# A change to a kernel

A Trainium2 kernel in raw Bass. Each change is traced through the code before it is run; then its result is given, and at the end why.

## The inputs

The reference program's inputs, by name, type and shape:

~~~text
dense_ctx: float32 [1024, 16]
ids: int32 [1024, 39]
tbl_0: float32 [125000, 16]
tbl_1: float32 [1000, 16]
tbl_2: float32 [1250, 16]
tbl_3: float32 [1000, 16]
tbl_4: float32 [1000, 16]
tbl_5: float32 [1000, 16]
tbl_6: float32 [125000, 16]
tbl_7: float32 [1000, 16]
tbl_8: float32 [125000, 16]
tbl_9: float32 [1250, 16]
tbl_10: float32 [12500, 16]
tbl_11: float32 [1000, 16]
tbl_12: float32 [12500, 16]
tbl_13: float32 [125000, 16]
tbl_14: float32 [125000, 16]
tbl_15: float32 [1250, 16]
tbl_16: float32 [1000, 16]
tbl_17: float32 [12500, 16]
tbl_18: float32 [1250, 16]
tbl_19: float32 [12500, 16]
tbl_20: float32 [12500, 16]
tbl_21: float32 [1000, 16]
tbl_22: float32 [1000, 16]
tbl_23: float32 [1250, 16]
tbl_24: float32 [1000, 16]
tbl_25: float32 [1000, 16]
tbl_26: float32 [1000, 16]
tbl_27: float32 [1000, 16]
tbl_28: float32 [1000, 16]
tbl_29: float32 [12500, 16]
tbl_30: float32 [125000, 16]
tbl_31: float32 [1000, 16]
tbl_32: float32 [125000, 16]
tbl_33: float32 [125000, 16]
tbl_34: float32 [1000, 16]
tbl_35: float32 [12500, 16]
tbl_36: float32 [1250, 16]
tbl_37: float32 [125000, 16]
tbl_38: float32 [125000, 16]
W_top1: float32 [272, 512]
b_top1: float32 [512]
W_top2: float32 [512, 256]
b_top2: float32 [256]
W_top3: float32 [256, 1]
L0_rec_w0: float32 [39, 39, 128]
L0_rec_w1: float32 [39, 64, 128]
L0_rec_w2: float32 [39, 64, 128]
L0_rec_b0: float32 [128]
L0_rec_b1: float32 [128]
L0_rec_b2: float32 [128]
~~~

## The kernel

This version passes the check below.

~~~python
from contextlib import ExitStack
import concourse.bass as bass
from concourse import mybir
P = 128
F32 = mybir.dt.float32
F32R = mybir.dt.float32r
I32 = mybir.dt.int32
ALU = mybir.AluOpType
ACT = mybir.ActivationFunctionType
AX = mybir.AxisListType
BATCH, FIELDS, DIM = 1024, 39, 16
SIZE = 128
HALF = SIZE // 2
DENSE, TOP1, TOP2 = 16, 512, 256
BT = P
NBT = BATCH // BT
DT = 4
COLS = DT * BT
TPB = DIM // DT
TILES = NBT * TPB
DELTAS = FIELDS // 2 + 1
REP0 = 3
ROWS0 = REP0 * FIELDS
CH0 = -(-DELTAS // REP0)
R, C = 8, 16
NI = -(-FIELDS // R)
NJ = HALF // C
CHK = NI * NJ
WIDTH = 4
GROUPS = (-(-CH0 // WIDTH), CHK // WIDTH, CHK // WIDTH)
PLACE0 = (0, GROUPS[0], GROUPS[0] + GROUPS[1])
PER_STEP = sum(GROUPS)
SPLIT = (1, 3)
NSPLIT = len(SPLIT)
LO_LAG = 1
RING = 4
PARTS = 2
LEAVE = 2
X0_SLOTS = 2
X0_SAVED = 4
SLICES = 2
assert PER_STEP % RING == 0 and NSPLIT % PARTS == 0 and CHK % WIDTH == 0 and NJ % WIDTH == 0
WHOLE_CHUNKS = [c for c in range(CHK) if c // WIDTH not in SPLIT]
SPLIT_CHUNKS = [c for c in range(CHK) if c // WIDTH in SPLIT]
def chunks_of(layer, g):
    return range(WIDTH * g, min(WIDTH * g + WIDTH, CH0 if layer == 0 else CHK))
def is_split(layer, g):
    return layer > 0 and g in SPLIT
def slot_of(layer, g):
    return (PLACE0[layer] + g) % RING
def layers_of(step):
    return [(layer, step - layer) for layer in range(3) if 0 <= step - layer < TILES]
def number_groups():
    t = {k: {} for k in ("number", "split", "whole_held", "split_held", "part_held", "slice", "slice_held")}
    slots, parts, slices, n = {}, [], [], 0
    for step in range(TILES + 2):
        for layer, _ in layers_of(step):
            for g in range(GROUPS[layer]):
                at, slot = (step, layer, g), slot_of(layer, g)
                t["number"][at], t["split"][at] = n, len(parts)
                if layer > 0:
                    t["slice"][at] = len(slices)
                    if len(slices) >= SLICES:
                        t["slice_held"][at] = slices[-SLICES]
                    slices.append(n)
                if slot in slots:
                    kind, number = slots[slot]
                    t[kind][at] = number
                slots[slot] = ("whole_held", n)
                if is_split(layer, g):
                    if len(parts) >= PARTS:
                        t["part_held"][at] = parts[-PARTS]
                    slots[slot] = ("split_held", len(parts))
                    parts.append(n)
                n += 1
    return t
TABLE = number_groups()
GROWTH = {k: TPB * (2 * NSPLIT if k in ("split", "split_held") else PER_STEP) for k in TABLE}
GROWTH["slice"] = TPB * 2 * NI
for _k in TABLE:
    for _s, _l, _g in TABLE["number"]:
        if 2 * TPB <= _s < TPB * (NBT - 1):
            _now, _then = TABLE[_k].get((_s, _l, _g)), TABLE[_k].get((_s - TPB, _l, _g))
            assert _now == (None if _then is None else _then + GROWTH[_k])
def known(i):
    return type(i) is int
def tile_exists(i, j, lag):
    return not known(i) or 0 <= TPB * i + j - lag < TILES
def look_up(table, i, j, layer, g=0):
    if known(i):
        return TABLE[table].get((TPB * i + j, layer, g))
    first = TABLE[table].get((2 * TPB + j, layer, g))
    return None if first is None else (i - 2) * GROWTH[table] + first
def turn(i, j, lag, slots):
    return i * (TPB // slots) + (j - lag) // slots
def build(nc, tables, ids, ident, w0a, w0b, w1, w2, w1s, w2s, biases, dense_t, wt1, wt1d, wt2, wt3, out):
    ctx = ExitStack()
    with ctx:
        def sb(name, shape, dt=F32):
            return ctx.enter_context(nc.sbuf_tensor(name, shape, dt))
        def pb(name, shape):
            return ctx.enter_context(nc.psum_tensor(name, shape, F32))
        def sem(name):
            return ctx.enter_context(nc.semaphore(name))
        id_sb = sb("id_sb", [P, P])
        w0_sb = sb("w0_sb", [ROWS0, CH0, SIZE])
        w1_sb = sb("w1_sb", [P, len(WHOLE_CHUNKS), SIZE])
        w2_sb = sb("w2_sb", [P, len(WHOLE_CHUNKS), SIZE])
        w_hi = sb("w_hi", [P, 2, len(SPLIT_CHUNKS), SIZE], F32R)
        w_lo = sb("w_lo", [P, 2, len(SPLIT_CHUNKS), SIZE], F32R)
        bias_sb = sb("bias_sb", [P, 9])
        dense_sb = sb("dense_sb", [DENSE, BATCH])
        wt1_sb = sb("wt1_sb", [P, 2, TOP1])
        wt1d_sb = sb("wt1d_sb", [DENSE, TOP1])
        wt2_sb = sb("wt2_sb", [P, TOP1 // P, TOP2])
        wt3_sb = sb("wt3_sb", [P, TOP2 // P])
        idx = sb("idx", [P, FIELDS], I32)
        gathered = sb("gathered", [P, FIELDS, DIM])
        emb = sb("emb", [P, DIM, ROWS0])
        x0 = sb("x0", [ROWS0, X0_SLOTS, COLS])
        x0_rot = sb("x0_rot", [ROWS0, CH0, COLS])
        x0_spread = [sb(f"x0_spread{layer}", [P, NI, COLS]) for layer in (1, 2)]
        x1 = sb("x1", [HALF, COLS])
        x2 = sb("x2", [P, COLS])
        x_spread = [sb(f"x{layer}_spread", [P, NJ, COLS]) for layer in (1, 2)]
        prod = sb("prod", [P, RING, WIDTH, COLS])
        hi = sb("hi", [P, PARTS, WIDTH, COLS], F32R)
        lo = sb("lo", [P, PARTS, WIDTH, COLS], F32R)
        flat = prod[:].rearrange("p r c n -> p (r c n)")
        n_split = len(SPLIT_CHUNKS) * SIZE
        stage = flat[:, 0:2 * n_split].rearrange("p (l c n) -> p l c n", l=2, n=SIZE)
        w0b_sb = flat[0:ROWS0, 2 * n_split:2 * n_split + CH0 * SIZE].rearrange("p (c n) -> p c n", n=SIZE)
        direct = sb("direct", [P, 4, COLS])
        direct2 = sb("direct2", [P, 2, COLS])
        part = sb("part", [P, 2, BT, TPB])
        pooled = sb("pooled", [P, 2, BT])
        h1 = sb("h1", [P, TOP1 // P, BT])
        h2 = sb("h2", [P, TOP2 // P, BT])
        y = sb("y", [1, BATCH])
        z = [pb(f"z{layer}", [SIZE, COLS]) for layer in range(3)]
        turned = pb("turned", [P, 2, COLS])
        top_ps = pb("top_ps", [P, TOP1 // P, BT])
        h1_ps = top_ps
        h2_ps = top_ps[:, 0:TOP2 // P, :]
        y_ps = top_ps[0:1, 0, :]
        x0_slice = pb("x0_slice", [P, SLICES, COLS])
        w0_landed = sem("w0_landed")
        w_landed = sem("w_landed")
        bias_landed = sem("bias_landed")
        id_landed = sem("id_landed")
        top_landed = sem("top_landed")
        stage_landed = sem("stage_landed")
        hi_weights = sem("hi_weights")
        w0_summed = sem("w0_summed")
        lo_weights = sem("lo_weights")
        idx_landed = sem("idx_landed")
        rot_free = sem("rot_free")
        spread_free = sem("spread_free")
        rows_free = sem("rows_free")
        ids_there = sem("ids_there")
        rows_gathered = sem("rows_gathered")
        emb_ready = sem("emb_ready")
        tile_turned = sem("tile_turned")
        x0_ready = sem("x0_ready")
        rot_landed = sem("rot_landed")
        spreads_landed = [sem(f"spreads{layer}_landed") for layer in (1, 2)]
        x0_saved = sem("x0_saved")
        x1_saved = sem("x1_saved")
        x2_saved = sem("x2_saved")
        group_made = sem("group_made")
        slice_made = sem("slice_made")
        hi_made = sem("hi_made")
        lo_made = sem("lo_made")
        group_used = sem("group_used")
        x1_ready = sem("x1_ready")
        x2_ready = sem("x2_ready")
        direct_ready = [sem(f"direct{layer}_ready") for layer in range(3)]
        direct_summed = sem("direct_summed")
        direct2_summed = sem("direct2_summed")
        pooled_ready = sem("pooled_ready")
        h1_done = sem("h1_done")
        h1_ready = sem("h1_ready")
        h2_done = sem("h2_done")
        h2_ready = sem("h2_ready")
        y_done = sem("y_done")
        y_ready = sem("y_ready")
        out_written = sem("out_written")
        x0_dram = nc.dram_tensor("x0_dram", (X0_SAVED, 2 * FIELDS, COLS), F32, kind="Internal")
        x1_dram = nc.dram_tensor("x1_dram", (2, HALF, COLS), F32, kind="Internal")
        x2_dram = nc.dram_tensor("x2_dram", (2, HALF, COLS), F32, kind="Internal")
        block = ctx.enter_context(nc.Block())
        @block.sync
        def _(sp):
            sp.dma_start(id_sb[:], ident).then_inc(id_landed, 16)
            sp.dma_start(bias_sb[:], biases).then_inc(bias_landed, 16)
            sp.dma_start(w0_sb[:], w0a).then_inc(w0_landed, 16)
            sp.dma_start(w0b_sb, w0b).then_inc(w0_landed, 16)
            sp.dma_start(stage[:, 0], w1s).then_inc(stage_landed, 16)
            sp.dma_start(stage[:, 1], w2s).then_inc(stage_landed, 16)
            sp.dma_start(w1_sb[:], w1).then_inc(w_landed, 16)
            sp.dma_start(w2_sb[:], w2).then_inc(w_landed, 16)
            for dst, src in ((dense_sb, dense_t), (wt1_sb, wt1), (wt1d_sb, wt1d), (wt2_sb, wt2), (wt3_sb, wt3)):
                sp.dma_start(dst[:], src).then_inc(top_landed, 16)
            def save_x0(i, j, lag):
                sp.wait_ge(x0_ready, TPB * i + j - lag + 1)
                sp.dma_start(x0_dram[(j - lag) % X0_SAVED],
                             x0[0:2 * FIELDS, (j - lag) % X0_SLOTS, :]).then_inc(x0_saved, 16)
            def rotate_x0(i, j, lag):
                sp.wait_ge(x0_saved, 16 * (TPB * i + j - lag + 1))
                for r in range(REP0):
                    src = bass.AP(x0_dram, ((j - lag) % X0_SAVED * 2 * FIELDS + r) * COLS,
                                  [[COLS, FIELDS], [REP0 * COLS, CH0], [1, COLS]])
                    sp.dma_start(x0_rot[r * FIELDS:(r + 1) * FIELDS, :, :], src).then_inc(rot_landed, 16)
            def save_half(i, j, lag, x, ready, dram, saved):
                sp.wait_ge(ready, TPB * i + j - lag + 1)
                sp.dma_start(dram[(j - lag) % 2], x).then_inc(saved, 16)
            def spread(i, j, lag, layer):
                dram, saved = ((x1_dram, x1_saved), (x2_dram, x2_saved))[layer - 1]
                landed = spreads_landed[layer - 1]
                src = bass.AP(x0_dram, (j - lag) % X0_SAVED * 2 * FIELDS * COLS,
                              [[0, C], [NI * COLS, R], [1, NI * COLS]])
                sp.dma_start(x0_spread[layer - 1][:].rearrange("p i n -> p (i n)"), src).then_inc(landed, 16)
                sp.wait_ge(saved, 16 * (TPB * i + j - lag + 1))
                src = bass.AP(dram, (j - lag) % 2 * HALF * COLS, [[NJ * COLS, C], [0, R], [1, NJ * COLS]])
                sp.dma_start(x_spread[layer - 1][:].rearrange("p j n -> p (j n)"), src).then_inc(landed, 16)
            def step(i, j):
                if tile_exists(i, j, 2):
                    if tile_exists(i, j, 3):
                        sp.wait_ge(group_made, look_up("number", i, j, 0 if tile_exists(i, j, 0) else
                                                       1 if tile_exists(i, j, 1) else 2))
                    spread(i, j, 2, 2)
                if tile_exists(i, j, -1):
                    save_x0(i, j, -1)
                    sp.wait_ge(group_made, look_up("number", i, j, 0) + GROUPS[0])
                    sp.sem_inc(rot_free, 1)
                    rotate_x0(i, j, -1)
                if tile_exists(i, j, 0):
                    save_half(i, j, 0, x1[:], x1_ready, x1_dram, x1_saved)
                    if tile_exists(i, j, 1):
                        sp.wait_ge(group_made, look_up("number", i, j, 1) + GROUPS[1])
                        sp.sem_inc(spread_free, 1)
                    spread(i, j, 0, 1)
                if tile_exists(i, j, 1):
                    save_half(i, j, 1, x2[HALF:P], x2_ready, x2_dram, x2_saved)
            save_x0(0, 0, 0)
            rotate_x0(0, 0, 0)
            for j in range(TPB):
                step(0, j)
            with sp.Fori(1, NBT - 1) as i:
                for j in range(TPB):
                    step(i, j)
            for j in range(TPB + 2):
                step(NBT - 1, j)
            sp.wait_ge(y_ready, NBT + 1)
            sp.dma_start(out.rearrange("b o -> o b"), y[:]).then_inc(out_written, 16)
            sp.wait_ge(out_written, 16)
        @block.gpsimd
        def _(pool):
            def gather(b):
                if not known(b) or b > 0:
                    pool.wait_ge(emb_ready, REP0 * b)
                    pool.sem_inc(rows_free, 1)
                pool.dma_start(idx[:], ids[b]).then_inc(idx_landed, 16)
                pool.wait_ge(idx_landed, 16 * (b + 1))
                pool.sem_inc(ids_there, 1)
                for f in range(FIELDS):
                    pool.indirect_dma_start(gathered[:, f, :], None, tables[f],
                                            bass.IndirectOffsetOnAxis(idx[:, f:f + 1], 0)
                                            ).then_inc(rows_gathered, 16)
            gather(0)
            with pool.Fori(1, NBT) as b:
                gather(b)
        @block.tensor
        def _(pe):
            def turn_tile(i, j, lag):
                q, bank = (j - lag) % TPB, (j - lag) % 2
                pe.wait_ge(emb_ready, REP0 * (turn(i, j, lag, TPB) + 1))
                if tile_exists(i, j, lag + 2):
                    pe.wait_ge(x0_ready, TPB * i + j - lag - 1)
                for d in range(DT):
                    mm = nc.tensor.transpose(turned[0:ROWS0, bank, d * BT:(d + 1) * BT],
                                             emb[:, q * DT + d, :], id_sb[:])
                mm.then_inc(tile_turned, 1)
            def interact(i, j, layer):
                t = TPB * i + j - layer
                if tile_exists(i, j, layer + 1):
                    pe.wait_ge(direct_ready[layer], t)
                    if layer < 2:
                        pe.wait_ge((x1_ready, x2_ready)[layer], t)
                w, rows = (w0_sb, w1_sb, w2_sb)[layer], ROWS0 if layer == 0 else P
                for g in range(GROUPS[layer]):
                    if is_split(layer, g):
                        part = SPLIT.index(g) % PARTS
                        for c in chunks_of(layer, g):
                            k, n = c % WIDTH, SPLIT_CHUNKS.index(c)
                            if k == 0:
                                pe.wait_ge(hi_made, look_up("split", i, j, layer, g) + 1)
                            nc.tensor.matmul(z[layer][:], w_lo[:, layer - 1, n, :], hi[:, part, k, :],
                                             start=False, stop=False)
                            nc.tensor.matmul(z[layer][:], w_hi[:, layer - 1, n, :], hi[:, part, k, :],
                                             start=False, stop=False)
                            if k == 0:
                                pe.wait_ge(lo_made, look_up("split", i, j, layer, g) + 1)
                            mm = nc.tensor.matmul(z[layer][:], w_hi[:, layer - 1, n, :], lo[:, part, k, :],
                                                  start=False, stop=False)
                    else:
                        pe.wait_ge(group_made, look_up("number", i, j, layer, g) + 1)
                        for c in chunks_of(layer, g):
                            n = c if layer == 0 else WHOLE_CHUNKS.index(c)
                            mm = nc.tensor.matmul(z[layer][:], w[0:rows, n, :],
                                                  prod[0:rows, slot_of(layer, g), c % WIDTH, :], start=(c == 0),
                                                  stop=(c == chunks_of(layer, GROUPS[layer] - 1)[-1]))
                    mm.then_inc(group_used, 1)
            def top1(b):
                pe.wait_ge(pooled_ready, 2 * (b + 1))
                pe.wait_ge(y_ready, b + 1)
                for m in range(TOP1 // P):
                    for k in range(2):
                        nc.tensor.matmul(h1_ps[:, m, :], wt1_sb[:, k, m * P:(m + 1) * P], pooled[:, k, :],
                                         start=(k == 0), stop=False)
                    mm = nc.tensor.matmul(h1_ps[:, m, :], wt1d_sb[:, m * P:(m + 1) * P],
                                          dense_sb[:, bass.ds(b * BT, BT)], start=False, stop=True)
                mm.then_inc(h1_done, 1)
            def top2(b):
                pe.wait_ge(h1_ready, 4 * (b + 1))
                for m in range(TOP2 // P):
                    for k in range(TOP1 // P):
                        mm = nc.tensor.matmul(h2_ps[:, m, :], wt2_sb[:, k, m * P:(m + 1) * P], h1[:, k, :],
                                              start=(k == 0), stop=(k == TOP1 // P - 1))
                mm.then_inc(h2_done, 1)
            def top3(b):
                pe.wait_ge(h2_ready, 2 * (b + 1))
                for k in range(TOP2 // P):
                    mm = nc.tensor.matmul(y_ps[:, 0:BT], wt3_sb[:, k:k + 1], h2[:, k, :],
                                          start=(k == 0), stop=(k == TOP2 // P - 1))
                mm.then_inc(y_done, 1)
            def step(i, j):
                top = (not known(i) or i > 0)
                if tile_exists(i, j, 0):
                    interact(i, j, 0)
                if tile_exists(i, j, -2):
                    turn_tile(i, j, -2)
                if top and j == 3:
                    top2(i - 1)
                if tile_exists(i, j, 1):
                    interact(i, j, 1)
                if top and j == 3:
                    top3(i - 1)
                if top and j == 2:
                    top1(i - 1)
                if tile_exists(i, j, 2):
                    interact(i, j, 2)
            pe.wait_ge(id_landed, 16)
            turn_tile(0, 0, 0)
            turn_tile(0, 1, 0)
            pe.wait_ge(w0_summed, 1)
            pe.wait_ge(lo_weights, 1)
            pe.wait_ge(w_landed, 32)
            pe.wait_ge(top_landed, 80)
            for j in range(TPB):
                step(0, j)
            with pe.Fori(1, NBT - 1) as i:
                for j in range(TPB):
                    step(i, j)
            for j in range(TPB + 2):
                if j < TPB:
                    step(NBT - 1, j)
                elif j == TPB:
                    interact(NBT - 1, j, 1)
                    interact(NBT - 1, j, 2)
                else:
                    interact(NBT - 1, j, 2)
            top1(NBT - 1)
            top2(NBT - 1)
            top3(NBT - 1)
        @block.vector
        def _(dve):
            def lo_part(i, j, layer, g):
                part = SPLIT.index(g) % PARTS
                dve.wait_ge(hi_made, look_up("split", i, j, layer, g) + 1)
                nc.vector.tensor_tensor(lo[:, part], prod[:, slot_of(layer, g)], hi[:, part],
                                        ALU.subtract).then_inc(lo_made, 1)
            def products(i, j, layer):
                lag = layer
                if layer == 0:
                    dve.wait_ge(rot_landed, 16 * REP0 * (TPB * i + j + 1))
                else:
                    dve.wait_ge(spreads_landed[layer - 1], 32 * (TPB * i + j - lag + 1))
                for g in range(GROUPS[layer]):
                    whole, split = look_up("whole_held", i, j, layer, g), look_up("split_held", i, j, layer, g)
                    if whole is not None:
                        dve.wait_ge(group_used, whole + 1)
                    if split is not None:
                        dve.wait_ge(lo_made, split + 1)
                    c0, n = chunks_of(layer, g)[0], len(chunks_of(layer, g))
                    if layer == 0:
                        rows = ROWS0
                        left, right = x0[:, j % X0_SLOTS:j % X0_SLOTS + 1, :], x0_rot[:, c0:c0 + n, :]
                    else:
                        rows = P
                        dve.wait_ge(slice_made, look_up("slice", i, j, layer, g) + 1)
                        bank = (NI * (layer - 1) + c0 // NJ) % SLICES
                        left = x0_slice[:, bank:bank + 1, :]
                        right = x_spread[layer - 1][:, c0 % NJ:c0 % NJ + n, :]
                    nc.vector.tensor_tensor(prod[0:rows, slot_of(layer, g), 0:n, :],
                                            left.to_broadcast([rows, n, COLS]), right,
                                            ALU.mult).then_inc(group_made, 1)
                    if is_split(layer, g - LO_LAG):
                        lo_part(i, j, layer, g - LO_LAG)
                    if layer == 2 and g == 1:
                        sums(i, j)
                for g in range(GROUPS[layer] - LO_LAG, GROUPS[layer]):
                    if is_split(layer, g):
                        lo_part(i, j, layer, g)
            def sum_direct(i, j):
                t = TPB * i + j - 2
                dve.wait_ge(direct_ready[0], t + 1)
                dve.wait_ge(direct_ready[1], t + 1)
                nc.vector.tensor_reduce(part[:, 0, :, (j - 2) % TPB],
                                        direct[:, (j - 2) % 4, :].rearrange("p (d b) -> p b d", d=DT),
                                        AX.X, ALU.add).then_inc(direct_summed, 1)
            def sum_direct2(i, j):
                t = TPB * i + j - 3
                dve.wait_ge(direct_ready[2], t + 1)
                nc.vector.tensor_reduce(part[:, 1, :, (j - 3) % TPB],
                                        direct2[:, (j - 3) % 2, :].rearrange("p (d b) -> p b d", d=DT),
                                        AX.X, ALU.add).then_inc(direct2_summed, 1)
            def pool_batch_tile(b, layer01):
                if layer01:
                    dve.wait_ge(direct_summed, TPB * (b + 1))
                else:
                    dve.wait_ge(direct2_summed, TPB * (b + 1))
                k = 0 if layer01 else 1
                nc.vector.tensor_reduce(pooled[:, k, :], part[:, k, :, :],
                                        AX.X, ALU.add).then_inc(pooled_ready, 1)
            def sums(i, j):
                top = not known(i) or i > 0
                if tile_exists(i, j, 2):
                    sum_direct(i, j)
                    if j == 1 and top:
                        pool_batch_tile(i - 1, True)
                if tile_exists(i, j, 3):
                    sum_direct2(i, j)
                    if j == 2 and top:
                        pool_batch_tile(i - 1, False)
            def step(i, j):
                for layer in range(3):
                    if tile_exists(i, j, layer):
                        products(i, j, layer)
            dve.wait_ge(w0_landed, 32)
            nc.vector.tensor_tensor(w0_sb[:], w0_sb[:], w0b_sb, ALU.add).then_inc(w0_summed, 1)
            dve.wait_ge(hi_weights, 1)
            nc.vector.tensor_tensor(w_lo[:], stage, w_hi[:], ALU.subtract).then_inc(lo_weights, 1)
            dve.wait_ge(lo_weights, 1)
            for j in range(TPB):
                step(0, j)
            with dve.Fori(1, NBT - 1) as i:
                for j in range(TPB):
                    step(i, j)
            for j in range(TPB):
                step(NBT - 1, j)
            last = NBT - 1
            step(last, TPB)
            step(last, TPB + 1)
            pool_batch_tile(last, True)
            sum_direct2(last, TPB + 2)
            pool_batch_tile(last, False)
        @block.scalar
        def _(act):
            def hi_part(i, j, layer, g):
                held = look_up("part_held", i, j, layer, g)
                act.wait_ge(group_made, look_up("number", i, j, layer, g) + 1)
                if held is not None:
                    act.wait_ge(group_used, held + 1)
                nc.scalar.copy(hi[:, SPLIT.index(g) % PARTS], prod[:, slot_of(layer, g)]).then_inc(hi_made, 1)
            def take_slice(i, j, layer, g):
                t = TPB * i + j - layer
                if g == 0:
                    act.wait_ge(spreads_landed[layer - 1], 32 * (t + 1))
                held = look_up("slice_held", i, j, layer, g)
                if held is not None:
                    act.wait_ge(group_made, held + 1)
                nc.scalar.copy(x0_slice[:, (NI * (layer - 1) + g) % SLICES, :],
                               x0_spread[layer - 1][:, g, :]).then_inc(slice_made, 1)
            def leave(i, j, layer):
                t, jt = TPB * i + j - layer, j - layer
                act.wait_ge(group_used, look_up("number", i, j, layer) + GROUPS[layer])
                zl, b = z[layer], bias_sb[:, layer:layer + 1]
                if layer == 2:
                    nc.scalar.activation(direct2[:, jt % 2, :], zl[:], ACT.Relu,
                                         bias=b).then_inc(direct_ready[2], 1)
                    return
                on = slice(0, HALF) if layer == 0 else slice(HALF, P)
                stay = slice(HALF, P) if layer == 0 else slice(0, HALF)
                x, ready, saved = ((x1, x1_ready, x1_saved), (x2, x2_ready, x2_saved))[layer]
                if tile_exists(i, j, layer + 1):
                    act.wait_ge(saved, 16 * t)
                nc.scalar.activation(x[on, :], zl[on, :], ACT.Relu,
                                     bias=b[on, :]).then_inc(ready, 1)
                nc.scalar.activation(direct[stay, jt % 4, :], zl[stay, :], ACT.Relu,
                                     bias=b[stay, :]).then_inc(direct_ready[layer], 1)
            def order_rows(b):
                act.wait_ge(rows_gathered, 16 * FIELDS * (b + 1))
                if not known(b) or b > 0:
                    act.wait_ge(tile_turned, TPB * b)
                for r in range(REP0):
                    nc.scalar.copy(emb[:, :, r * FIELDS:(r + 1) * FIELDS],
                                   gathered[:].rearrange("p f d -> p d f")).then_inc(emb_ready, 1)
            def take_x0(i, j, lag):
                t = TPB * i + j - lag
                act.wait_ge(tile_turned, t + 1)
                nc.scalar.copy(x0[:, (j - lag) % X0_SLOTS, :],
                               turned[0:ROWS0, (j - lag) % 2, :]).then_inc(x0_ready, 1)
            def relu_top(b, src, dst, chunks, done, ready, col):
                act.wait_ge(done, b + 1)
                for m in range(chunks):
                    nc.scalar.activation(dst[:, m, :], src[:, m, :], ACT.Relu,
                                         bias=bias_sb[:, col + m:col + m + 1]).then_inc(ready, 1)
            def relu_top1(b):
                relu_top(b, h1_ps, h1, TOP1 // P, h1_done, h1_ready, 3)
            def relu_top2(b):
                relu_top(b, h2_ps, h2, TOP2 // P, h2_done, h2_ready, 3 + TOP1 // P)
            def take_y(b):
                act.wait_ge(y_done, b + 1)
                nc.scalar.copy(y[:, bass.ds(b * BT, BT)], y_ps[:, 0:BT]).then_inc(y_ready, 1)
            def step(i, j):
                top = not known(i) or i > 0
                for layer in range(3):
                    for g in range(GROUPS[layer]):
                        after = (layer, g + 1) if g + 1 < GROUPS[layer] else (layer + 1, 0)
                        if 0 < after[0] < 3 and tile_exists(i, j, after[0]):
                            take_slice(i, j, *after)
                        if is_split(layer, g) and tile_exists(i, j, layer):
                            hi_part(i, j, layer, g)
                        place = PLACE0[layer] + g
                        if place == LEAVE:
                            if tile_exists(i, j, 3):
                                leave(i, j - 1, 2)
                        if place == PLACE0[1] + LEAVE:
                            if tile_exists(i, j, 0):
                                leave(i, j, 0)
                            if tile_exists(i, j, -2):
                                take_x0(i, j, -2)
                            if j == 1 and (not known(i) or i < NBT - 1):
                                order_rows(i + 1)
                            if top and j == 3:
                                relu_top2(i - 1)
                        if place == PLACE0[2] + LEAVE:
                            if tile_exists(i, j, 1):
                                leave(i, j, 1)
                            if top and j == 2:
                                relu_top1(i - 1)
                            if top and j == 3:
                                take_y(i - 1)
            act.sem_inc(y_ready, 1)
            act.wait_ge(stage_landed, 32)
            nc.scalar.copy(w_hi[:], stage).then_inc(hi_weights, 1)
            act.wait_ge(bias_landed, 16)
            order_rows(0)
            take_x0(0, 0, 0)
            take_x0(0, 1, 0)
            for j in range(TPB):
                step(0, j)
            with act.Fori(1, NBT - 1) as i:
                for j in range(TPB):
                    step(i, j)
            last = NBT - 1
            for j in range(TPB):
                step(last, j)
            step(last, TPB)
            step(last, TPB + 1)
            leave(last, TPB + 1, 2)
            relu_top1(last)
            relu_top2(last)
            take_y(last)
def kernel(**inputs):
    import numpy as np
    import concourse.bacc as bacc
    from concourse.bass_utils import run_bass_kernel_spmd
    given = {k: np.asarray(v) for k, v in inputs.items()}
    w0 = given["L0_rec_w0"]
    w0a = np.zeros((ROWS0, CH0, SIZE), w0.dtype)
    w0b = np.zeros((ROWS0, CH0, SIZE), w0.dtype)
    h = np.arange(FIELDS)
    for delta in range(DELTAS):
        rows, c = slice(delta % REP0 * FIELDS, (delta % REP0 + 1) * FIELDS), delta // REP0
        w0a[rows, c] = w0[h, (h + delta) % FIELDS]
        if delta:
            w0b[rows, c] = w0[(h + delta) % FIELDS, h]
    def spread_weights(w):
        padded = np.zeros((R * NI, HALF, SIZE), w.dtype)
        padded[:FIELDS] = w
        return padded.reshape(R, NI, C, NJ, SIZE).transpose(2, 0, 1, 3, 4).reshape(P, CHK, SIZE)
    def swap(w, axis):
        return np.concatenate([w.take(range(HALF, SIZE), axis), w.take(range(HALF), axis)], axis)
    def columns(v):
        return v.reshape(-1, P).T
    t1 = given["W_top1"]
    w1 = spread_weights(swap(given["L0_rec_w1"], 2))
    w2 = spread_weights(given["L0_rec_w2"])
    arrays = {
        "ids": given["ids"].reshape(NBT, BT, FIELDS),
        "ident": np.eye(P, dtype=np.float32),
        "w0a": w0a,
        "w0b": w0b,
        "w1": w1[:, WHOLE_CHUNKS],
        "w2": w2[:, WHOLE_CHUNKS],
        "w1s": w1[:, SPLIT_CHUNKS],
        "w2s": w2[:, SPLIT_CHUNKS],
        "biases": np.concatenate([columns(v) for v in (given["L0_rec_b0"], swap(given["L0_rec_b1"], 0),
                                                       given["L0_rec_b2"], given["b_top1"], given["b_top2"])], 1),
        "dense_t": given["dense_ctx"].T,
        "wt1": np.stack([np.concatenate([t1[HALF:2 * HALF], t1[:HALF]]), t1[P:2 * P]], 1),
        "wt1d": t1[2 * P:],
        "wt2": given["W_top2"].reshape(TOP1 // P, P, TOP2).transpose(1, 0, 2),
        "wt3": given["W_top3"].reshape(TOP2 // P, P).T,
    }
    for f in range(FIELDS):
        arrays[f"tbl_{f}"] = given[f"tbl_{f}"]
    arrays = {k: np.ascontiguousarray(v) for k, v in arrays.items()}
    nc = bacc.Bacc("TRN2", target_bir_lowering=False, num_devices=1)
    aps = {k: nc.dram_tensor(k, v.shape, mybir.dt.from_np(v.dtype), kind="ExternalInput").ap()
           for k, v in arrays.items()}
    out = nc.dram_tensor("out", (BATCH, 1), F32, kind="ExternalOutput").ap()
    tables = [aps.pop(f"tbl_{f}") for f in range(FIELDS)]
    build(nc, tables, out=out, **aps)
    r = run_bass_kernel_spmd(nc, [arrays], core_ids=[0])
    return r.results[0]["out"]
~~~

## The check

Each version is built for the chip and then run in the instruction-level simulator with its race detector on. The run must end, and the outputs must be finite and agree with the reference within bounds. A version can fail by a data race, a semaphore race, a deadlock, NaN or inf, wrong values, a read of memory that it has not written, or a refusal by the build. The simulator fills memory that was never written with NaN and refuses most reads of bytes that still belong to an earlier tile.

## Change 1, to the kernel above

~~~diff
--- before.py
+++ after.py
@@ -31,6 +31,8 @@
 PLACE0 = (0, GROUPS[0], GROUPS[0] + GROUPS[1])
 PER_STEP = sum(GROUPS)
 SPLIT = (1, 3)
+POOL_SPLIT = (1,)
+SHARE = [range(6 * k, min(6 * k + 6, 39)) for k in range(7)] + [range(0)]
 NSPLIT = len(SPLIT)
 LO_LAG = 1
 RING = 4
@@ -51,13 +53,15 @@
 def layers_of(step):
     return [(layer, step - layer) for layer in range(3) if 0 <= step - layer < TILES]
 def number_groups():
-    t = {k: {} for k in ("number", "split", "whole_held", "split_held", "part_held", "slice", "slice_held")}
+    t = {k: {} for k in ("number", "split", "whole_held", "split_held", "hi", "pool_split",
+                        "pool_held", "part_held", "slice", "slice_held")}
     slots, parts, slices, n = {}, [], [], 0
+    counts = {"split": 0, "pool_split": 0}
     for step in range(TILES + 2):
         for layer, _ in layers_of(step):
             for g in range(GROUPS[layer]):
                 at, slot = (step, layer, g), slot_of(layer, g)
-                t["number"][at], t["split"][at] = n, len(parts)
+                t["number"][at] = n
                 if layer > 0:
                     t["slice"][at] = len(slices)
                     if len(slices) >= SLICES:
@@ -70,12 +74,19 @@
                 if is_split(layer, g):
                     if len(parts) >= PARTS:
                         t["part_held"][at] = parts[-PARTS]
-                    slots[slot] = ("split_held", len(parts))
                     parts.append(n)
+                    mine = "pool_split" if g in POOL_SPLIT else "split"
+                    t[mine][at] = counts[mine]
+                    t["hi"][at] = len(parts) - 1
+                    slots[slot] = ("pool_held" if g in POOL_SPLIT else "split_held", counts[mine])
+                    counts[mine] += 1
                 n += 1
     return t
 TABLE = number_groups()
-GROWTH = {k: TPB * (2 * NSPLIT if k in ("split", "split_held") else PER_STEP) for k in TABLE}
+GROWTH = {k: TPB * PER_STEP for k in TABLE}
+GROWTH["hi"] = TPB * 2 * NSPLIT
+GROWTH["split"] = GROWTH["split_held"] = TPB * 2 * (NSPLIT - len(POOL_SPLIT))
+GROWTH["pool_split"] = GROWTH["pool_held"] = TPB * 2 * len(POOL_SPLIT)
 GROWTH["slice"] = TPB * 2 * NI
 for _k in TABLE:
     for _s, _l, _g in TABLE["number"]:
@@ -171,6 +182,7 @@
         slice_made = sem("slice_made")
         hi_made = sem("hi_made")
         lo_made = sem("lo_made")
+        pool_lo_made = sem("pool_lo_made")
         group_used = sem("group_used")
         x1_ready = sem("x1_ready")
         x2_ready = sem("x2_ready")
@@ -256,20 +268,46 @@
             sp.wait_ge(out_written, 16)
         @block.gpsimd
         def _(pool):
-            def gather(b):
+            def lo_part(i, j, layer, g):
+                pool.wait_ge(hi_made, look_up("hi", i, j, layer, g) + 1)
+                nc.gpsimd.tensor_tensor(lo[:, SPLIT.index(g) % PARTS], prod[:, slot_of(layer, g)],
+                                        hi[:, SPLIT.index(g) % PARTS], ALU.subtract).then_inc(pool_lo_made, 1)
+            def fetch_ids(b):
                 if not known(b) or b > 0:
                     pool.wait_ge(emb_ready, REP0 * b)
                     pool.sem_inc(rows_free, 1)
                 pool.dma_start(idx[:], ids[b]).then_inc(idx_landed, 16)
                 pool.wait_ge(idx_landed, 16 * (b + 1))
                 pool.sem_inc(ids_there, 1)
-                for f in range(FIELDS):
+            def gather(fields):
+                for f in fields:
                     pool.indirect_dma_start(gathered[:, f, :], None, tables[f],
                                             bass.IndirectOffsetOnAxis(idx[:, f:f + 1], 0)
                                             ).then_inc(rows_gathered, 16)
-            gather(0)
-            with pool.Fori(1, NBT) as b:
-                gather(b)
+            def step(i, j, gathers):
+                if gathers and j == 2:
+                    fetch_ids(i + 2)
+                for layer in (1, 2):
+                    if tile_exists(i, j, layer):
+                        for g in POOL_SPLIT:
+                            lo_part(i, j, layer, g)
+                    if gathers:
+                        gather(SHARE[2 * ((j - 2) % TPB) + layer - 1])
+            fetch_ids(0)
+            gather(range(FIELDS))
+            fetch_ids(1)
+            gather(range(FIELDS))
+            step(0, 0, False)
+            step(0, 1, False)
+            with pool.Fori(0, NBT - 2) as i:
+                step(i, 2, True)
+                step(i, 3, True)
+                step(i + 1, 0, True)
+                step(i + 1, 1, True)
+            step(NBT - 2, 2, False)
+            step(NBT - 2, 3, False)
+            for j in range(TPB + 2):
+                step(NBT - 1, j, False)
         @block.tensor
         def _(pe):
             def turn_tile(i, j, lag):
@@ -294,12 +332,14 @@
                         for c in chunks_of(layer, g):
                             k, n = c % WIDTH, SPLIT_CHUNKS.index(c)
                             if k == 0:
-                                pe.wait_ge(hi_made, look_up("split", i, j, layer, g) + 1)
+                                pe.wait_ge(hi_made, look_up("hi", i, j, layer, g) + 1)
                             nc.tensor.matmul(z[layer][:], w_lo[:, layer - 1, n, :], hi[:, part, k, :],
                                              start=False, stop=False)
                             nc.tensor.matmul(z[layer][:], w_hi[:, layer - 1, n, :], hi[:, part, k, :],
                                              start=False, stop=False)
-                            if k == 0:
+                            if k == 0 and g in POOL_SPLIT:
+                                pe.wait_ge(pool_lo_made, look_up("pool_split", i, j, layer, g) + 1)
+                            elif k == 0:
                                 pe.wait_ge(lo_made, look_up("split", i, j, layer, g) + 1)
                             mm = nc.tensor.matmul(z[layer][:], w_hi[:, layer - 1, n, :], lo[:, part, k, :],
                                                   start=False, stop=False)
@@ -377,7 +417,7 @@
         def _(dve):
             def lo_part(i, j, layer, g):
                 part = SPLIT.index(g) % PARTS
-                dve.wait_ge(hi_made, look_up("split", i, j, layer, g) + 1)
+                dve.wait_ge(hi_made, look_up("hi", i, j, layer, g) + 1)
                 nc.vector.tensor_tensor(lo[:, part], prod[:, slot_of(layer, g)], hi[:, part],
                                         ALU.subtract).then_inc(lo_made, 1)
             def products(i, j, layer):
@@ -392,6 +432,9 @@
                         dve.wait_ge(group_used, whole + 1)
                     if split is not None:
                         dve.wait_ge(lo_made, split + 1)
+                    on_pool = look_up("pool_held", i, j, layer, g)
+                    if on_pool is not None:
+                        dve.wait_ge(pool_lo_made, on_pool + 1)
                     c0, n = chunks_of(layer, g)[0], len(chunks_of(layer, g))
                     if layer == 0:
                         rows = ROWS0
@@ -405,12 +448,12 @@
                     nc.vector.tensor_tensor(prod[0:rows, slot_of(layer, g), 0:n, :],
                                             left.to_broadcast([rows, n, COLS]), right,
                                             ALU.mult).then_inc(group_made, 1)
-                    if is_split(layer, g - LO_LAG):
+                    if is_split(layer, g - LO_LAG) and g - LO_LAG not in POOL_SPLIT:
                         lo_part(i, j, layer, g - LO_LAG)
                     if layer == 2 and g == 1:
                         sums(i, j)
                 for g in range(GROUPS[layer] - LO_LAG, GROUPS[layer]):
-                    if is_split(layer, g):
+                    if is_split(layer, g) and g not in POOL_SPLIT:
                         lo_part(i, j, layer, g)
             def sum_direct(i, j):
                 t = TPB * i + j - 2
~~~

### Trace

1. The diff, hunk by hunk.
 - Constants: `POOL_SPLIT = (1,)` and `SHARE`, seven ranges of fields plus an empty one.
 - `number_groups`: new tables "hi", "pool_split" and "pool_held"; "split" now counts only the groups whose low part stays on VectorE.
 - `GROWTH`: new slopes for these tables.
 - Semaphore `pool_lo_made`.
 - GpSimd program: low parts for g = 1 (reads `prod`, `hi`; writes `lo[:, 0]`), `fetch_ids`, a shared-out `gather` (`idx`, `gathered`, `rows_gathered`) and a new loop.
 - TensorE: `hi_made` is looked up by "hi"; for g = 1 the low part is awaited on `pool_lo_made`.
 - VectorE: `lo_part` by "hi", a new wait on "pool_held", and g = 1 skipped in both places that call `lo_part`.

2. Constants. DELTAS = 20, CH0 = 7, GROUPS = (2, 5, 5), PLACE0 = (0, 2, 7), PER_STEP = 12. `range(6*k, min(6*k+6, 39))` for k = 0..6 gives six sixes and then 36..38, which is 39 fields with none repeated. `SHARE[2 * ((j - 2) % TPB) + layer - 1]` gives j = 2: 0, 1; j = 3: 2, 3; j = 0: 4, 5; j = 1: 6, 7. The largest index, 7, is the empty range. Each batch gets exactly 39 gathers.

3. Do the tables count correctly? Step 0 has no split group. Step 1 has two (layer 1), and each later full step has four. `t["hi"][at] = len(parts) - 1` comes after the append, so layer 1 g = 1 has 0 at step 1, 2 at step 2 and 6 at step 3. ScalarE makes one `hi_made` increment per split group in that order, so "hi" + 1 is the right count. "pool_split" is 0 at step 1, then 1 and 2 at step 2, so its slope per batch tile is 4 * 2 * 1 = 8. "split" has the same slope. "hi" grows by 16. "pool_held" stores a pool count and grows by 8; "part_held", "whole_held" and "slice_held" store n and grow by 48. The import-time assertion holds.

4. The GpSimd loop starts at i = 0, below the range that the assertion covers. Does `(i - 2) * GROWTH[table] + first` hold there? Only "hi" is looked up, at steps 2 and 3. At step 10 layer 1 g = 1 has 2 + 4 * 8 = 34; 34 - 32 = 2, which equals the direct value. Layer 2 g = 1 gives 36 - 32 = 4, also direct. Step 3 gives 38 - 32 = 6. With j = 2 or 3 both layers exist, so `tile_exists` returning true for a register index is correct. The suspicion closes.

5. GpSimd order of steps: `step(0, 0, False)` emits nothing. `step(0, 1, False)` emits layer 1 only. The loop i = 0..5 covers steps (i, 2), (i, 3), (i+1, 0), (i+1, 1), ending at (6, 1). Then come (6, 2), (6, 3) and (7, 0..5). At (7, 4) layers 1 and 2 are tiles 31 and 30; at (7, 5) layer 1 would be tile 32 and is skipped, while layer 2 is tile 31. That is 64 low parts, matching 32 tiles times two layers.

6. `lo[:, 0]` may still be read by TensorE when GpSimd writes it. GpSimd waits `hi_made` at "hi" + 1. ScalarE raised that count after `act.wait_ge(group_used, held + 1)`, with held = `parts[-PARTS]`, the previous group with part 0. `group_used` is attached to that group's last matmul, which reads `lo`. The chain orders the write.

7. `hi[:, 0]` is read by GpSimd; could ScalarE overwrite it? The same `group_used` wait needs a matmul that TensorE issues after `pe.wait_ge(pool_lo_made, look_up("pool_split", ...) + 1)`, and that increment is on the subtract itself. The overwrite therefore comes after the read.

8. `prod` slot reuse. Layer 1 g = 1 is place 3, slot 3, next used at place 7 in a full step. At step 1 layer 2 is absent, so the next user is place 3 of step 2. The tables are filled by walking real groups, so "pool_held" at (2, 1, 1) is 0. VectorE waits for `pool_lo_made` >= 1. Layer 2 g = 1 is place 8, slot 0, next used at place 0 of the following step. The wait also covers ScalarE's read of the slot, since GpSimd waited for `hi_made`. For g = 3, `split_held` with the VectorE-only count matches `lo_made`.

9. Removed VectorE waits: `lo_part` for g = 1 also made VectorE wait on `hi_made`. Does something else lean on that? `pooled` is overwritten at step (i, 1) after `top1(i-2)` read it at step (i-1, 2); TensorE issues many later groups whose `group_used` VectorE still awaits through "whole_held". `part` is written and read by VectorE: the reads wait on `direct_summed` and `direct2_summed`, and its overwrites in the next step come behind `group_used` of groups made after the reads, which VectorE still awaits through "whole_held". `direct` and `direct2` are guarded through `group_used` and `group_made`, which keep their places. Nothing depended on the removed pair.

10. `idx` and `gathered`. `fetch_ids(b)` waits `emb_ready` >= 3b, which ScalarE reaches only after `rows_gathered` >= 624 b and its three copies of batch b-1. So every gather reading `idx` has landed and `gathered` has been read before either is overwritten. The later wait on `idx_landed` at 16(b+1) precedes the first gather of b. In the loop b = i + 2 runs 2..7, within `ids[0..7]`; batches 0 and 1 are in the prologue.

11. Shared increments on `rows_gathered`: could a gather of batch b+1 fill the count for b? The Trainium skill on DMA warns of two DMAs in flight sharing a semaphore. Here the wait is for the sum of all DMAs issued so far, and the next batch is issued only after `emb_ready` has passed. No other increments can meet it.

12. Deadlock. ScalarE's `order_rows(i+2)` runs at step (i+1, 1), place 4, after `hi_part` of layer 1 g = 1. GpSimd's last needed share, `SHARE[6]`, follows only `lo_part(i+1, 1, 1, 1)`, whose `hi_made` has already come. The layer 2 low part comes after it. `fetch_ids(i+2)` at (i, 2) waits for `order_rows(i+1)` at ScalarE's (i, 1). That needs `tile_turned` >= 4(i+1), issued by TensorE in step (i, 1) after layer 0. VectorE's layer 0 groups there need the low part of (i, 0, 2, 1), already earlier in GpSimd's stream. For i = 0, batch 1's rows need only `emb_ready` >= 3. No cycle appears.

13. Within VectorE, layer 2 g = 0 waits for the layer 1 g = 1 low part. ScalarE's `hi_part` for it needs the product already made and TensorE's earlier group; `take_slice` for g = 2 before it waits only for layer 1 group 0. This also drains.

14. Operands on GpSimd: `prod`, `hi` and `lo` are all SBUF, 128 partitions, `[P, 4, 512]`, so the ban on PSUM is not touched. Each Q7 core handles its own 16 partitions, and consecutive subtracts alternate with semaphore waits on ScalarE. `hi` and `lo` are float32r; the Trainium skill does not say whether a GpSimd output in that dtype is accepted. All four chunks of a group with layer > 0 are written, as CHK = 20 divides by 4, so no unwritten bytes are read.

15. Values: prod - hi is the same subtract as before, and the TensorE order of terms is unchanged. Port contention with VectorE costs time only.

16. Weighing: no fault was found. The riskiest new access is GpSimd's write of `lo[:, 0]` against TensorE's earlier reads, closed by `act.wait_ge(group_used, held + 1)` ahead of `hi_made`. The remaining doubt is build acceptance of the float32r output on GpSimd and of the `i + 2` index. The forecast is a pass.

Verdict before the run: it passes the check (chance of passing: 85 in 100).

### Result

The version passed the check. It also gave the right result on a Trainium2 chip.

## Why change 1 passed

A near version deadlocked:

~~~text
DeadlockException: Deadlock detected!
simulate(): machine quiescent with 31 timeline(s) still parked — deadlock:
  core 0 I-1357: parked on SemWait { wait: SyncWait { sync_type: semaphore, id: 126, ant_name: Some("hi_made"), wait_mode: sem_ge_reg, wait_value: None, wait_reg: Some("PE_tmp_1354") }, receive_overhead_ns: 29 }
  core 0 I-219: parked on SemWait { wait: SyncWait { sync_type: semaphore, id: 124, ant_name: Some("group_made"), wait_mode: sem_ge_reg, wait_value: None, wait_reg: Some("SP_tmp_216") }, receive_overhead_ns: 0 }
[cut]
~~~

From that version to this one:

~~~diff
--- before.py
+++ after.py
@@ -33,5 +33,5 @@
 SPLIT = (1, 3)
 POOL_SPLIT = (1,)
-SHARE = [range(5 * k, min(5 * k + 5, 39)) for k in range(8)]
+SHARE = [range(6 * k, min(6 * k + 6, 39)) for k in range(7)] + [range(0)]
 NSPLIT = len(SPLIT)
 LO_LAG = 1
~~~

The easiest place to break was the order of gathers against low parts on GpSimd. In `step(i + 1, 1, True)` the layer 2 `lo_part` waits for `hi_made`, and only then is `SHARE[7]` issued. ScalarE, in the same step, calls `order_rows(i + 2)` at place 4. That call waits for `16 * FIELDS * (b + 1)`, all 39 gathers, before the layer 2 `hi_part` at place 8.

Here `[range(0)]` makes `SHARE[7]` empty, and `SHARE[0]` to `SHARE[6]` hold all 39 fields. The last of these follows the layer 1 low part, whose `hi_part` is at place 3, before `order_rows`.

With `range(5 * k, ...)` for eight shares, fields 35 to 38 sat in `SHARE[7]`. At the first such step, batch 2, ScalarE needs 1872 while 78 + 35 = 113 gathers give 1808. GpSimd needs `hi_made` 17 before issuing the other four, and ScalarE cannot make it: a cycle.

The message shows a wait on `hi_made` through `PE_tmp_1354`, likely TensorE at layer 1 g = 3, and one on `group_made` through `SP_tmp_216`. Both are likely victims; the two engines of the cycle are in the cut part. The rule comes from the code's waits and each engine's program order.

The trace in hindsight. The forecast was right. Step 12 decided it: it names `SHARE[6]` as the last needed share and sets it against `order_rows(i+2)` and `hi_part`. Step 2 supplies the empty `SHARE[7]` that this needs. Step 16 names the write of `lo[:, 0]` as the riskiest access, whereas the near version broke at the gather order. Step 14 left open whether GpSimd may write float32r, and step 16 added the `i + 2` index; the check's pass settles that the build takes both, and the separate chip run gave the right result.

To carry over. When work that one engine waits for in full is spread between waits on that same engine, check that its last piece is issued before any wait that the waiting engine can satisfy only afterwards.
